# Hand-synchronised five-engine kernel for the whole recommendation tower: gathers, NOT/AND/OR field fusion in split float32r matmuls, and the top MLP with streamed weights

A Trainium2 kernel in raw Bass, reviewed for correctness before it was run.

## The reference

~~~python
import numpy as np
import jax
import jax.numpy as jnp
def _softmax(x, axis=-1):
    return jax.nn.softmax(x, axis=axis)
def _gelu(x):
    return jax.nn.gelu(x, approximate=True)
def _silu(x):
    return jax.nn.silu(x)
def _sigmoid(x):
    return jax.nn.sigmoid(x)
def _layernorm(x, axis=-1, eps=1e-05):
    m = jnp.mean(x, axis=axis, keepdims=True)
    v = jnp.var(x, axis=axis, keepdims=True)
    return (x - m) / jnp.sqrt(v + eps)
def _scatter_add(tgt, idx, src, axis=0):
    return tgt.at[idx].add(src)
def _segment_sum(src, seg, n):
    return jax.ops.segment_sum(src, seg, n)
kernel_name = 'mk_dlrm_tower_d1_rec_r8_51d1a9'
def setup_inputs(seed: int=0):
    np.random.seed(seed)
    _w = jnp.asarray
    def _rec_inputs():
        import jax
        import jax.numpy as jnp
        _tk = jax.random.key(seed)
        dense_ctx = jax.random.normal(jax.random.fold_in(_tk, 190), (512, 16), jnp.float32)
        ids = jnp.stack([jax.random.randint(jax.random.fold_in(_tk, 200 + f), (512,), 0, v, jnp.int32) for f, v in enumerate([1250, 1250, 1250, 1250, 12500, 1250, 1250, 1250])], axis=1)
        tbl_0 = 0.05 * jax.random.normal(jax.random.fold_in(_tk, 500 + 0), (1250, 1024), jnp.float32)
        tbl_1 = 0.05 * jax.random.normal(jax.random.fold_in(_tk, 500 + 1), (1250, 1024), jnp.float32)
        tbl_2 = 0.05 * jax.random.normal(jax.random.fold_in(_tk, 500 + 2), (1250, 1024), jnp.float32)
        tbl_3 = 0.05 * jax.random.normal(jax.random.fold_in(_tk, 500 + 3), (1250, 1024), jnp.float32)
        tbl_4 = 0.05 * jax.random.normal(jax.random.fold_in(_tk, 500 + 4), (12500, 1024), jnp.float32)
        tbl_5 = 0.05 * jax.random.normal(jax.random.fold_in(_tk, 500 + 5), (1250, 1024), jnp.float32)
        tbl_6 = 0.05 * jax.random.normal(jax.random.fold_in(_tk, 500 + 6), (1250, 1024), jnp.float32)
        tbl_7 = 0.05 * jax.random.normal(jax.random.fold_in(_tk, 500 + 7), (1250, 1024), jnp.float32)
        _rk = jax.random.fold_in(_tk, 7)
        W_top1 = 0.0310087 * jax.random.normal(jax.random.fold_in(_tk, 801), (1040, 512), jnp.float32)
        W_top2 = 0.0441942 * jax.random.normal(jax.random.fold_in(_tk, 802), (512, 256), jnp.float32)
        W_top3 = 0.0625 * jax.random.normal(jax.random.fold_in(_tk, 803), (256, 1), jnp.float32)
        b_top1 = jnp.zeros((512,), jnp.float32)
        b_top2 = jnp.zeros((256,), jnp.float32)
        return (dense_ctx, ids, tbl_0, tbl_1, tbl_2, tbl_3, tbl_4, tbl_5, tbl_6, tbl_7, W_top1, b_top1, W_top2, b_top2, W_top3)
    dense_ctx, ids, tbl_0, tbl_1, tbl_2, tbl_3, tbl_4, tbl_5, tbl_6, tbl_7, W_top1, b_top1, W_top2, b_top2, W_top3 = _rec_inputs()
    def _L0_rec_setup():
        import jax, jax.numpy as jnp
        import numpy as np
        B, F, H = (1024, 8, 1024)
        def _linear_params(key, fan_in, fan_out):
            kw, kb = jax.random.split(key)
            w = jax.random.normal(kw, (fan_in, fan_out), dtype=jnp.float32) * 0.02
            b = jax.random.normal(kb, (fan_out,), dtype=jnp.float32) * 0.02
            return (w, b)
        key = jax.random.key(seed)
        ks = jax.random.split(key, 7)
        field_vectors = jax.random.normal(ks[0], (B, F, H), dtype=jnp.float32)
        Wn1, bn1 = _linear_params(ks[1], H, H)
        Wn2, bn2 = _linear_params(ks[2], H, H)
        Wa1, ba1 = _linear_params(ks[3], 2 * H, H)
        Wa2, ba2 = _linear_params(ks[4], H, H)
        Wo1, bo1 = _linear_params(ks[5], 2 * H, H)
        Wo2, bo2 = _linear_params(ks[6], H, H)
        not_idx = jnp.array([2, 3], dtype=jnp.int64)
        and_pairs = jnp.array([[0, 1], [2, 3]], dtype=jnp.int64)
        or_pairs = jnp.array([[4, 5]], dtype=jnp.int64)
        return {'field_vectors': field_vectors, 'Wn1': Wn1, 'bn1': bn1, 'Wn2': Wn2, 'bn2': bn2, 'Wa1': Wa1, 'ba1': ba1, 'Wa2': Wa2, 'ba2': ba2, 'Wo1': Wo1, 'bo1': bo1, 'Wo2': Wo2, 'bo2': bo2, 'not_idx': not_idx, 'and_pairs': and_pairs, 'or_pairs': or_pairs}
    _L0_rec_all = _L0_rec_setup()
    _L0_rec_in = {k: v for k, v in _L0_rec_all.items() if k in ('Wn1', 'bn1', 'Wn2', 'bn2', 'Wa1', 'ba1', 'Wa2', 'ba2', 'Wo1', 'bo1', 'Wo2', 'bo2', 'not_idx', 'and_pairs', 'or_pairs')}
    del _L0_rec_all
    return {'dense_ctx': dense_ctx, 'ids': ids, 'tbl_0': tbl_0, 'tbl_1': tbl_1, 'tbl_2': tbl_2, 'tbl_3': tbl_3, 'tbl_4': tbl_4, 'tbl_5': tbl_5, 'tbl_6': tbl_6, 'tbl_7': tbl_7, 'W_top1': W_top1, 'b_top1': b_top1, 'W_top2': W_top2, 'b_top2': b_top2, 'W_top3': W_top3, 'L0_rec_Wn1': _L0_rec_in['Wn1'], 'L0_rec_bn1': _L0_rec_in['bn1'], 'L0_rec_Wn2': _L0_rec_in['Wn2'], 'L0_rec_bn2': _L0_rec_in['bn2'], 'L0_rec_Wa1': _L0_rec_in['Wa1'], 'L0_rec_ba1': _L0_rec_in['ba1'], 'L0_rec_Wa2': _L0_rec_in['Wa2'], 'L0_rec_ba2': _L0_rec_in['ba2'], 'L0_rec_Wo1': _L0_rec_in['Wo1'], 'L0_rec_bo1': _L0_rec_in['bo1'], 'L0_rec_Wo2': _L0_rec_in['Wo2'], 'L0_rec_bo2': _L0_rec_in['bo2'], 'L0_rec_not_idx': _L0_rec_in['not_idx'], 'L0_rec_and_pairs': _L0_rec_in['and_pairs'], 'L0_rec_or_pairs': _L0_rec_in['or_pairs']}
def reference(dense_ctx, ids, tbl_0, tbl_1, tbl_2, tbl_3, tbl_4, tbl_5, tbl_6, tbl_7, W_top1, b_top1, W_top2, b_top2, W_top3, L0_rec_Wn1, L0_rec_bn1, L0_rec_Wn2, L0_rec_bn2, L0_rec_Wa1, L0_rec_ba1, L0_rec_Wa2, L0_rec_ba2, L0_rec_Wo1, L0_rec_bo1, L0_rec_Wo2, L0_rec_bo2, L0_rec_not_idx, L0_rec_and_pairs, L0_rec_or_pairs):
    import jax
    import jax.numpy as jnp
    def _L0_rec_ref(field_vectors, Wn1, bn1, Wn2, bn2, Wa1, ba1, Wa2, ba2, Wo1, bo1, Wo2, bo2, not_idx, and_pairs, or_pairs):
        import jax, jax.numpy as jnp
        import numpy as np
        B, F, H = (1024, 8, 1024)
        def _linear_params(key, fan_in, fan_out):
            kw, kb = jax.random.split(key)
            w = jax.random.normal(kw, (fan_in, fan_out), dtype=jnp.float32) * 0.02
            b = jax.random.normal(kb, (fan_out,), dtype=jnp.float32) * 0.02
            return (w, b)
        num_fields = field_vectors.shape[1]
        x_not = jnp.take(field_vectors, not_idx, axis=1)
        t = jnp.tanh(jax.nn.relu(x_not @ Wn1 + bn1) @ Wn2 + bn2)
        iv = field_vectors.at[:, not_idx, :].set(t)
        def pair_fuse(pairs, W1, b1, W2, b2):
            v = jnp.concatenate([jnp.take(iv, pairs[:, 0], axis=1), jnp.take(iv, pairs[:, 1], axis=1)], axis=-1)
            return jax.nn.relu(v @ W1 + b1) @ W2 + b2
        and_out = pair_fuse(and_pairs, Wa1, ba1, Wa2, ba2)
        or_out = pair_fuse(or_pairs, Wo1, bo1, Wo2, bo2)
        processed = jnp.zeros((num_fields,), dtype=field_vectors.dtype).at[and_pairs.reshape(-1)].set(1.0).at[or_pairs.reshape(-1)].set(1.0)
        remaining = 1.0 - processed
        sum_res = and_out.sum(axis=1) + or_out.sum(axis=1) + jnp.einsum('bfh,f->bh', iv, remaining)
        count = and_pairs.shape[0] + or_pairs.shape[0] + remaining.sum()
        return sum_res / count
    e = jnp.stack([tbl_0[ids[:, 0]], tbl_1[ids[:, 1]], tbl_2[ids[:, 2]], tbl_3[ids[:, 3]], tbl_4[ids[:, 4]], tbl_5[ids[:, 5]], tbl_6[ids[:, 6]], tbl_7[ids[:, 7]]], axis=1)
    z = _L0_rec_ref(e, L0_rec_Wn1, L0_rec_bn1, L0_rec_Wn2, L0_rec_bn2, L0_rec_Wa1, L0_rec_ba1, L0_rec_Wa2, L0_rec_ba2, L0_rec_Wo1, L0_rec_bo1, L0_rec_Wo2, L0_rec_bo2, L0_rec_not_idx, L0_rec_and_pairs, L0_rec_or_pairs)
    z = z.reshape(z.shape[0], -1)
    h = jnp.concatenate([z, dense_ctx], axis=1)
    h = jnp.maximum(h @ W_top1 + b_top1, 0.0)
    h = jnp.maximum(h @ W_top2 + b_top2, 0.0)
    y = h @ W_top3
    return y
_drawn_inputs = setup_inputs
def setup_inputs(seed=0):
    import zlib
    import numpy as np
    out = dict(_drawn_inputs(seed))
    spreads = {'b_top1': (0.0, 0.1), 'b_top2': (0.0, 0.1)}
    factors = {'tbl_0': 4.417,
     'tbl_1': 4.463,
     'tbl_2': 8.0,
     'tbl_3': 8.0,
     'tbl_4': 4.546,
     'tbl_5': 4.671,
     'L0_rec_Wn1': 8.0,
     'L0_rec_bn1': 8.0,
     'L0_rec_Wn2': 8.0,
     'L0_rec_bn2': 8.0,
     'L0_rec_Wa1': 2.948,
     'L0_rec_ba1': 3.85,
     'L0_rec_Wo1': 3.478,
     'L0_rec_bo1': 8.0,
     'L0_rec_Wo2': 2.725}
    for name, (base, spread) in spreads.items():
        noise = np.random.default_rng([zlib.crc32(name.encode()), seed]).standard_normal(out[name].shape)
        drawn = base * np.exp(spread * noise) if base else spread * noise
        out[name] = jnp.asarray(drawn.astype(out[name].dtype))
    for name, factor in factors.items():
        out[name] = (out[name] * factor).astype(out[name].dtype)
    return out
~~~

## The kernel

A first version; none has passed the check yet.

The kernel runs the whole tower in one program: eight embedding fields are gathered, the NOT layers and three pair fusions are applied, the leftover fields are summed, and a three-layer top MLP finishes the job. Each fp32 matmul operand before the last layer is split into a high and a low float32r part, and three matmuls per product recover fp32-like accuracy. Weights stream through a two-slot raw buffer and a four-slot split buffer. Gathers, transposes, splits and matmuls overlap across the engines through counting semaphores, and SBUF areas are reused from phase to phase.

~~~python
from contextlib import ExitStack
import concourse.bass as bass
from concourse import mybir
ALU = mybir.AluOpType
ACT = mybir.ActivationFunctionType
AX = mybir.AxisListType
F32 = mybir.dt.float32
F32R = mybir.dt.float32r
I32 = mybir.dt.int32
P = 128
B = 512
H = 1024
KT = H // P
BT = B // P
NF = 8
NSLOT = 8
NPAIR = 3
HALF = H // 2
MB, TB = 4, 4
WR = 4
RR = 2
D1, D2 = 512, 256
KD = 16
S_N1, S_N2, S_PAIR, S_L2, S_T1, S_T2, S_T3 = 0, 16, 32, 80, 88, 92, 94
C_PAIR, C_L2, C_T1, C_T2 = 16, 64, 80, 84
N_CHUNK = 85
U_N1, U_REST, U_SLOT = 8, 16, 24
V_N1, V_N2, V_A1, V_A2, V_O1, V_O2, V_T1, V_T2, V_W3 = 0, 8, 16, 24, 32, 40, 48, 52, 54
NV = 56
SPLIT_AT = {0: 3, 3: 4, 4: 5, 7: 6}
A0_AT = (2, 3, 6, 7)
REST_AT = (3, 3, 2, 3, 3, 2, 0, 0)
def steps_of_not_chunk(c):
    layer, j = divmod(c, KT)
    return 16 * layer + j // 2 * 4 + j % 2 + 3
def program(nc, table, ids, fields, chunks, vectors, dense, w_dense, out, offsets):
    V = table.shape[0]
    chunk_rows = chunks.rearrange("c p n -> (c p) n")
    half_rows = table.rearrange("v (g c) -> (v g) c", g=2)
    with ExitStack() as ctx:
        base = (nc.sbuf_base + 63) // 64 * 64
        used = [base]
        def place(name, shape, dt, at=None):
            size = 4
            for n in shape[1:]:
                size *= n
            if at is None:
                at = used[0]
                used[0] += (size + 31) // 32 * 32
            return nc.alloc_sbuf_tensor_at(name, shape, dt, offset=at)
        SPLIT = 2 * KT * B * 4
        area = [used[0] + i * SPLIT for i in range(4)]
        used[0] += 4 * SPLIT
        at_a, at_b, at_c, at_d = area
        xs = [place("x0_split", [P, 2, KT, B], F32R, at_a), place("x1_split", [P, 2, KT, B], F32R, at_b)]
        us = [place("u0_split", [P, 2, KT, B], F32R, at_c), place("u1_split", [P, 2, KT, B], F32R, at_d)]
        not_out = place("not_out", [P, 2, KT, B], F32, at_a)
        slot_split = [place("slot_even", [P, 2, KT, B], F32R, at_b), place("slot_odd", [P, 2, KT, B], F32R, at_c)]
        or_split = place("or_split", [P, 2, KT, B], F32R, at_a)
        and_split = place("and_split", [P, 2, KT, B], F32R, at_b)
        z_split = place("z_split", [P, 2, KT, B], F32R, at_c)
        rows1 = place("rows_input1", [P, 2, BT, HALF], F32, at_d)
        partial = place("partial", [P, KT, B], F32, at_d)
        and_sum = place("and_sum", [P, KT, B], F32, at_d + SPLIT // 2)
        h1_split = place("h1_split", [P, 2, D1 // P, B], F32R, at_d)
        h2 = place("h2", [P, D2 // P, B], F32, at_d + SPLIT // 2)
        y = place("y", [1, B], F32, at_d + SPLIT // 2 + D2 // P * B * 4)
        at_rows = used[0]
        rows = place("rows", [P, 2, BT, HALF], F32)
        rest_ring = place("rest_ring", [P, 2, H], F32, at_rows)
        rest_acc = place("rest_acc", [P, 2, H], F32, at_rows + 2 * H * 4)
        dense_raw = place("dense_raw", [KD, B + D1], F32, at_rows)
        dense_split = place("dense_split", [KD, 2, B + D1], F32R, at_rows + (B + D1) * 4)
        z_add = place("z_add", [P, KT, B], F32)
        w_raw = place("w_raw", [P, RR, KT * P], F32)
        w_split = place("w_split", [P, WR, 2, KT * P], F32R)
        ident = place("ident", [P, P], F32)
        vec = place("vec", [P, NV], F32)
        z_bias = place("z_bias", [P, KT], F32)
        ids_sb = place("ids_sb", [P, BT, NF], I32)
        fields_i = place("fields_i", [P, NSLOT], I32)
        fields_f = place("fields_f", [P, NSLOT], F32)
        field_no = place("field_no", [P, NF], F32)
        offs = place("offs", [P, NF], F32)
        row_no = place("row_no", [P, BT, NF], F32)
        onehot = place("onehot", [P, NSLOT, NF], F32)
        picked = place("picked", [P, NSLOT, BT, NF], F32)
        slot_row = place("slot_row", [P, NSLOT, BT], F32)
        slot_idx = place("slot_idx", [P, NSLOT, 2, BT], I32)
        idx_now = place("idx_now", [P, 2, BT], I32)
        is_t0 = place("is_t0", [P, NSLOT], F32)
        is_t1 = place("is_t1", [P, NSLOT], F32)
        skip = place("skip", [P, NSLOT], F32)
        masks = place("masks", [P, NSLOT * 2], I32)
        mask_now = place("mask_now", [P, 2], I32)
        paired = place("paired", [P, NF], F32)
        notted = place("notted", [P, NF], F32)
        remain = place("remain", [P, NF], F32)
        w_row = place("w_row", [P, NF], F32)
        rest_row = place("rest_row", [P, BT, NF], F32)
        rest_idx = place("rest_idx", [P, BT, NF], I32)
        w_not = place("w_not", [P, 2, NF], F32)
        w_t = place("w_t", [P, 2], F32)
        not_same = place("not_same", [P, 1], F32)
        n_rest = place("n_rest", [P, 1], F32)
        inv_count = place("inv_count", [P, 1], F32)
        nc.sbuf_tensor("fence", [P, used[0] - nc.sbuf_base], mybir.dt.uint8).__enter__()
        acc = [ctx.enter_context(nc.psum_tensor(f"acc{i}", [P, B], F32)) for i in range(MB)]
        tps = [ctx.enter_context(nc.psum_tensor(f"tps{i}", [P, BT, P], F32)) for i in range(TB)]
        def sem(name):
            return ctx.enter_context(nc.semaphore(name))
        ids_in = sem("ids_in")
        vec_in = sem("vec_in")
        dense_in = sem("dense_in")
        raw_in = [sem(f"raw_in{i}") for i in range(RR)]
        w_hi = sem("w_hi")
        w_lo = sem("w_lo")
        consts_set = sem("consts_set")
        prep = sem("prep")
        idx_set = sem("idx_set")
        idx_copied = sem("idx_copied")
        rows_in = [sem(f"rows_in{g}") for g in range(2)]
        rows1_in = [sem(f"rows1_in{g}") for g in range(2)]
        rest_in = [sem(f"rest_in{r}") for r in range(2)]
        rest_summed = sem("rest_summed")
        tr_done = sem("tr_done")
        tr_free = [sem(f"tr_free{i}") for i in range(TB)]
        picked0 = sem("picked0")
        picked1 = sem("picked1")
        op_hi = sem("op_hi")
        mm_done = sem("mm_done")
        acc_free = [sem(f"acc_free{i}") for i in range(MB)]
        hid_hi = sem("hid_hi")
        t_added = sem("t_added")
        mask_set = sem("mask_set")
        sum_zeroed = sem("sum_zeroed")
        pair_in = sem("pair_in")
        and_hi = sem("and_hi")
        and_lo = sem("and_lo")
        or_hi = sem("or_hi")
        z_fin = sem("z_fin")
        z_in = sem("z_in")
        z_hi = sem("z_hi")
        dense_hi = sem("dense_hi")
        dense_lo = sem("dense_lo")
        h1_hi = sem("h1_hi")
        y_set = sem("y_set")
        stored = sem("stored")
        block = ctx.enter_context(nc.Block())
        @block.sync
        def _(sp):
            sp.dma_start(ids_sb[:], ids.rearrange("(t p) f -> p t f", p=P)).then_inc(ids_in, 16)
            sp.dma_start(fields_i[:], fields.partition_broadcast(P)).then_inc(ids_in, 16)
            def load(chunk, c, r, first=False):
                if not first:
                    sp.wait_ge(w_lo, c - 1)
                sp.dma_start(w_raw[:, r, :], chunk_rows[bass.ds(chunk * P, P), :]).then_inc(raw_in[r], 16)
            load(0, 0, 0, first=True)
            load(1, 1, 1, first=True)
            sp.dma_start(vec[:], vectors).then_inc(vec_in, 16)
            with sp.Fori(1, 16) as i:
                for r in range(RR):
                    load(i * 2 + r, i * 2 + r, r)
            with sp.Fori(16, 40) as i:
                for r in range(RR):
                    load(i * 2 + (r - 16), i * 2 + r, r)
            sp.wait_ge(tr_done, U_SLOT + 6 * KT)
            sp.dma_start(dense_raw[:, 0:B], dense).then_inc(dense_in, 16)
            sp.dma_start(dense_raw[:, B:B + D1], w_dense).then_inc(dense_in, 16)
            for c in range(80, N_CHUNK):
                load(c - 16, c, c % RR)
            sp.wait_ge(y_set, 1)
            sp.dma_start(out.rearrange("b o -> o b"), y[:]).then_inc(stored, 16)
            sp.wait_ge(stored, 16)
        @block.gpsimd
        def _(pool):
            for f in range(NF):
                pool.memset(offs[:, f:f + 1], float(offsets[f]))
                pool.memset(field_no[:, f:f + 1], float(f))
            pool.memset(ident[:], 0.0).then_inc(consts_set, 1)
            pool.wait_ge(consts_set, 1)
            pool.affine_select(out=ident[:], in_=ident[:], compare_op=ALU.not_equal, fill=1.0, base=0,
                               pattern=[[-1, P]], channel_multiplier=1).then_inc(consts_set, 1)
            def gather(dst, src, idx, landed):
                pool.indirect_dma_start(dst, None, src, bass.IndirectOffsetOnAxis(ap=idx, axis=0),
                                        bounds_check=src.shape[0] - 1, oob_is_err=False).then_inc(landed, 16)
            pool.wait_ge(idx_set, 1)
            for g in range(2):
                for t in range(BT):
                    gather(rows[:, g, t, :], half_rows, slot_idx[:, 0, g, t:t + 1], rows_in[g])
            for g in range(2):
                for t in range(BT):
                    gather(rows1[:, g, t, :], half_rows, slot_idx[:, 1, g, t:t + 1], rows1_in[g])
            pool.wait_ge(idx_set, 2)
            pool.wait_ge(tr_done, KT)
            for n in range(BT * NF):
                if n >= 2:
                    pool.wait_ge(rest_summed, n - 1)
                gather(rest_ring[:, n % 2, :], table, rest_idx[:, n // NF, n % NF:n % NF + 1], rest_in[n % 2])
            pool.wait_ge(tr_done, U_SLOT)
            for g in range(2):
                for t in range(BT):
                    gather(rows[:, g, t, :], half_rows, slot_idx[:, 2, g, t:t + 1], rows_in[g])
            pool.wait_ge(mm_done, S_PAIR)
            pool.memset(and_sum[:], 0.0).then_inc(sum_zeroed, 1)
            with pool.Fori(1, 6) as s:
                for g in range(2):
                    pool.wait_ge(tr_done, s * KT + (U_SLOT - KT + 4 * g + 4))
                    pool.tensor_copy(idx_now[:, g, :], slot_idx[:].rearrange("p s g t -> p (s g t)")[
                        :, bass.ds(s * (2 * BT) + (4 + g) * BT, BT)]).then_inc(idx_copied, 1)
                    pool.wait_ge(idx_copied, s * 2 + (g - 1))
                    for t in range(BT):
                        gather(rows[:, g, t, :], half_rows, idx_now[:, g, t:t + 1], rows_in[g])
        @block.tensor
        def _(pe):
            def unit(src, bank, h):
                for t in range(BT):
                    c = h % 4 * P
                    ins = pe.transpose(tps[bank][:, t, :], src[:, h // 4, t, c:c + P], ident[:])
                ins.then_inc(tr_done, 1)
            def slot_unit(s, h, bank):
                if bank == 0:
                    pe.wait_ge(rows_in[h // 4], s * 64 + 128)
                pe.wait_ge(tr_free[bank], s * 2 + (U_SLOT + h) // 4)
                unit(rows, bank, h)
            def product(bank, w, x, k, wk, start, stop):
                lhs = [w_split[:, w, p, wk * P:(wk + 1) * P] for p in range(2)]
                for n, (a, b) in enumerate(((0, 0), (1, 0), (0, 1))):
                    ins = pe.matmul(acc[bank][:], lhs[a], x[:, b, k, :], start=start and n == 0, stop=stop and n == 2)
                return ins
            pe.wait_ge(consts_set, 2)
            for n in range(U_REST):
                if n % 4 == 0:
                    pe.wait_ge((rows_in if n < KT else rows1_in)[n // 4 % 2], 64)
                if n >= 4:
                    pe.wait_ge(tr_free[n % 4], n // 4)
                unit(rows if n < KT else rows1, n % 4, n % KT)
            with pe.Fori(0, 2) as hh:
                for u in range(8):
                    f, c = u % 4 // 2, u // 4 * 2 + u % 2
                    if u in (4, 7):
                        r = u // 6
                        pe.wait_ge(rest_summed, hh * 16 + 8 * (r + 1))
                        for q in range(2):
                            bank = 2 * r + q
                            pe.wait_ge(tr_free[bank], hh + U_REST // 4)
                            for h in range(4):
                                ins = pe.transpose(tps[bank][:, h, :], rest_acc[:, r, (4 * q + h) * P:(4 * q + h + 1) * P], ident[:])
                            ins.then_inc(tr_done, 1)
                    pe.wait_ge(tr_free[TB - 1], 2 * (f + 1))
                    pe.wait_ge(w_lo, hh * 4 + (c + 1))
                    pe.wait_ge(acc_free[u % 4], hh * 2 + u // 4)
                    for k in range(KT):
                        ins = product(u % 4, c, xs[f], k, k, k == 0, k == KT - 1)
                    ins.then_inc(mm_done, 1)
            for g in range(16):
                u, f, c = g % 8, g % 4 // 2, g % 8 // 4 * 2 + g % 2
                if u in A0_AT:
                    slot_unit(0, g // 8 * 4 + A0_AT.index(u), A0_AT.index(u))
                pe.wait_ge(acc_free[1 + 2 * f], 4)
                pe.wait_ge(w_lo, KT + g // 8 * 4 + c + 1)
                pe.wait_ge(acc_free[u % MB], (S_N2 + g) // MB)
                for k in range(KT):
                    ins = product(u % MB, c, us[f], k, k, k == 0, k == KT - 1)
                ins.then_inc(mm_done, 1)
            def slot_steps(s, par, build):
                for h in range(KT):
                    if build:
                        slot_unit(s + 1, h, h % 4)
                    pe.wait_ge(w_lo, s * KT + (C_PAIR + h + 1))
                    pe.wait_ge(acc_free[h % 4], s * 2 + (S_PAIR + h) // 4)
                    for k in range(KT):
                        if h == 0 and k in (0, 6, 7):
                            n = U_SLOT + max(k, 5)
                            pe.wait_ge(tr_free[n % TB], s * 2 + (n // TB + 1))
                        ins = product(h % 4, h % 4, slot_split[par], k, k, k == 0, k == KT - 1)
                    ins.then_inc(mm_done, 1)
            with pe.Fori(0, 2) as i:
                slot_steps(i * 2, 0, True)
                slot_steps(i * 2 + 1, 1, True)
            slot_steps(4, 0, True)
            slot_steps(5, 1, False)
            with pe.Fori(0, 2) as hh:
                for u in range(4):
                    pe.wait_ge(acc_free[u], hh + S_L2 // 4)
                    for part, x in enumerate((and_split, or_split)):
                        w = 2 * u + part
                        pe.wait_ge(w_lo, hh * 8 + (C_L2 + w + 1))
                        for k in range(KT):
                            if part == 0 and k == 0:
                                pe.wait_ge(and_lo, KT)
                            if part == 1 and k in (0, KT - 1):
                                pe.wait_ge(acc_free[2 + k // (KT - 1)], S_L2 // MB)
                            ins = product(u, w % 4, x, k, k, part + k == 0, part == 1 and k == KT - 1)
                    ins.then_inc(mm_done, 1)
            for j in range(D1 // P):
                pe.wait_ge(w_lo, C_T1 + j + 1)
                pe.wait_ge(acc_free[j], (S_T1 + j) // 4)
                pe.wait_ge(acc_free[2], S_T1 // MB)
                for k in range(KT - 1):
                    product(j, j, z_split, k, k, k == 0, False)
            pe.wait_ge(dense_lo, 1)
            pe.wait_ge(acc_free[3], S_T1 // MB)
            for j in range(D1 // P):
                product(j, j, z_split, KT - 1, KT - 1, False, False)
                for n, (a, b) in enumerate(((0, 0), (1, 0), (0, 1))):
                    ins = pe.matmul(acc[j][:], dense_split[:, a, B + j * P:B + (j + 1) * P], dense_split[:, b, 0:B],
                                    start=False, stop=n == 2)
                ins.then_inc(mm_done, 1)
            K2 = D1 // P
            pe.wait_ge(w_lo, C_T2 + 1)
            for j in range(D2 // P):
                pe.wait_ge(acc_free[j], (S_T2 + j) // 4)
                pe.wait_ge(acc_free[2], S_T2 // MB)
                for k in range(K2 - 1):
                    product(j, C_T2 % WR, h1_split, k, j * K2 + k, k == 0, False)
            pe.wait_ge(acc_free[3], S_T2 // MB)
            for j in range(D2 // P):
                product(j, C_T2 % WR, h1_split, K2 - 1, j * K2 + K2 - 1, False, True).then_inc(mm_done, 1)
            pe.wait_ge(vec_in, 16)
            pe.wait_ge(acc_free[2], (S_T3) // 4)
            for k in range(D2 // P):
                pe.wait_ge(acc_free[k], S_T2 // MB + 1)
                ins = pe.matmul(acc[2][0:1, :], vec[:, V_W3 + k:V_W3 + k + 1], h2[:, k, :], start=k == 0, stop=k == D2 // P - 1)
            ins.then_inc(mm_done, 1)
        @block.scalar
        def _(act):
            def weights_hi(r, rw, landed, steps=None):
                act.wait_ge(raw_in[rw], landed)
                if steps is not None:
                    act.wait_ge(mm_done, steps)
                act.copy(w_split[:, r, 0, :], w_raw[:, rw, :]).then_inc(w_hi, 1)
            def chunk_hi(c, steps=None):
                weights_hi(c % WR, c % RR, 16 * (c // RR + 1), steps)
            def slot_chunk_hi(s, h):
                weights_hi((h + 3) % WR, (h + 3) % RR, s * 64 + 16 * ((C_PAIR + h + 3) // RR + 1),
                           s * KT + (S_PAIR + h))
            def operand_hi(dst, h):
                act.copy(dst[:, 0, h, :], tps[h % TB][:].rearrange("p t b -> p (t b)")).then_inc(op_hi, 1)
            for c in range(3):
                chunk_hi(c)
            for n in range(2 * KT):
                act.wait_ge(tr_done, n + 1)
                operand_hi(xs[n // KT], n % KT)
            act.wait_ge(vec_in, 16)
            for g in range(16):
                u, f, j = g % 8, g % 4 // 2, g // 4 * 2 + g % 2
                if u in SPLIT_AT:
                    c = g // 8 * 4 + SPLIT_AT[u]
                    chunk_hi(c, steps_of_not_chunk(c - WR) if c >= WR else None)
                if u in (4, 7):
                    t = g // 8 * 2 + u // 6
                    for q in range(2):
                        n = U_REST + 2 * t + q
                        act.wait_ge(tr_done, n + 1)
                        act.copy(z_add[:, 4 * q:4 * q + 4, t * P:(t + 1) * P], tps[n % TB][:]).then_inc(tr_free[n % TB], 1)
                act.wait_ge(mm_done, g + 1)
                bias = vec[:, V_N1 + j:V_N1 + j + 1]
                act.activation(us[f][:, 0, j, :], acc[g % MB][:], ACT.Relu, bias=bias)
                act.activation(acc[g % MB][:], acc[g % MB][:], ACT.Relu, bias=bias).then_inc(hid_hi, 1)
            for g in range(16):
                u, f, j = g % 8, g % 4 // 2, g // 4 * 2 + g % 2
                if u in SPLIT_AT:
                    c = KT + g // 8 * 4 + SPLIT_AT[u]
                    chunk_hi(c, steps_of_not_chunk(c - WR))
                act.wait_ge(mm_done, S_N2 + g + 1)
                act.activation(not_out[:, f, j, :], acc[g % MB][:], ACT.Tanh,
                               bias=vec[:, V_N2 + j:V_N2 + j + 1]).then_inc(acc_free[g % MB], 1)
                if u in A0_AT:
                    h = g // 8 * 4 + A0_AT.index(u)
                    act.wait_ge(picked1, h + 1)
                    operand_hi(slot_split[0], h)
            def first_operand(s, bias_at):
                for h in range(KT):
                    slot_chunk_hi(s, h)
                    act.wait_ge(picked1, s * KT + (KT + h + 1))
                    operand_hi(slot_split[1], h)
                    act.wait_ge(mm_done, s * KT + (S_PAIR + h + 1))
                    act.activation(partial[:, h, :], acc[h % MB][:], ACT.Identity,
                                   bias=vec[:, bias_at + h:bias_at + h + 1]).then_inc(acc_free[h % MB], 1)
            with act.Fori(0, 2) as i:
                first_operand(i * 2, V_A1)
                for h in range(KT):
                    slot_chunk_hi(i * 2 + 1, h)
                    act.wait_ge(picked1, i * (2 * KT) + (2 * KT + h + 1))
                    operand_hi(slot_split[0], h)
            first_operand(4, V_O1)
            act.wait_ge(mm_done, S_PAIR + 5 * KT)
            act.wait_ge(acc_free[MB - 1], (S_PAIR + 4 * KT) // MB)
            for h in range(KT):
                if h < KT - 1:
                    slot_chunk_hi(5, h)
                act.copy(and_split[:, 0, h, :], and_sum[:, h, :]).then_inc(and_hi, 1)
                act.wait_ge(pair_in, 2 * KT + h + 1)
                act.activation(or_split[:, 0, h, :], acc[h % MB][:], ACT.Relu).then_inc(or_hi, 1)
            for j in range(KT):
                for c in (C_L2 + 2 + 2 * j, C_L2 + 3 + 2 * j):
                    chunk_hi(c, S_L2 + j)
                if j == 4:
                    act.wait_ge(dense_in, 32)
                    act.copy(dense_split[:, 0, :], dense_raw[:]).then_inc(dense_hi, 1)
                act.wait_ge(z_in, j + 1)
                act.copy(z_split[:, 0, j, :], acc[j % MB][:]).then_inc(z_hi, 1)
            for c in (C_T1 + 2, C_T1 + 3):
                chunk_hi(c, S_T1)
            chunk_hi(C_T2, S_T1 + 1)
            for j in range(D1 // P):
                act.wait_ge(mm_done, S_T1 + j + 1)
                bias = vec[:, V_T1 + j:V_T1 + j + 1]
                act.activation(h1_split[:, 0, j, :], acc[j][:], ACT.Relu, bias=bias)
                act.activation(acc[j][:], acc[j][:], ACT.Relu, bias=bias).then_inc(h1_hi, 1)
            for j in range(D2 // P):
                act.wait_ge(mm_done, S_T2 + j + 1)
                act.activation(h2[:, j, :], acc[j][:], ACT.Relu,
                               bias=vec[:, V_T2 + j:V_T2 + j + 1]).then_inc(acc_free[j], 1)
        @block.vector
        def _(dve):
            links = [0]
            def link(ins):
                links[0] += 1
                ins.then_inc(prep, 1)
                dve.wait_ge(prep, links[0])
            def cols(ap, n, *shape):
                return ap.broadcast_to([P, *shape]) if n is None else ap
            dve.wait_ge(consts_set, 1)
            dve.wait_ge(ids_in, 32)
            dve.tensor_copy(fields_f[:], fields_i[:])
            link(dve.tensor_tensor(row_no[:], ids_sb[:], offs[:].unsqueeze(1).broadcast_to([P, BT, NF]), ALU.add))
            link(dve.tensor_tensor(onehot[:], fields_f[:].unsqueeze(2).broadcast_to([P, NSLOT, NF]),
                                   field_no[:].unsqueeze(1).broadcast_to([P, NSLOT, NF]), ALU.is_equal))
            dve.tensor_scalar(is_t0[:], fields_f[:], fields_f[:, 0:1], None, ALU.is_equal)
            dve.tensor_scalar(is_t1[:], fields_f[:], fields_f[:, 1:2], None, ALU.is_equal)
            link(dve.tensor_tensor(picked[:], onehot[:].unsqueeze(2).broadcast_to([P, NSLOT, BT, NF]),
                                   row_no[:].unsqueeze(1).broadcast_to([P, NSLOT, BT, NF]), ALU.mult))
            dve.tensor_reduce(slot_row[:], picked[:], AX.X, ALU.add)
            link(dve.tensor_tensor(skip[:], is_t0[:], is_t1[:], ALU.max))
            link(dve.memset(skip[:, 0:2], 0.0))
            link(dve.scalar_tensor_tensor(out=slot_row[:], in0=skip[:].unsqueeze(2).broadcast_to([P, NSLOT, BT]),
                                          scalar=float(V), in1=slot_row[:], op0=ALU.mult, op1=ALU.add))
            dve.tensor_scalar(slot_idx[:, :, 0, :], slot_row[:], 2.0, None, ALU.mult)
            dve.tensor_scalar(slot_idx[:, :, 1, :], slot_row[:], 2.0, 1.0, ALU.mult, ALU.add).then_inc(idx_set, 1)
            def lo_of_weights(r, rw, made):
                dve.wait_ge(w_hi, made)
                dve.tensor_tensor(w_split[:, r, 1, :], w_raw[:, rw, :], w_split[:, r, 0, :].bitcast(F32),
                                  ALU.subtract).then_inc(w_lo, 1)
            def chunk_lo(c):
                lo_of_weights(c % WR, c % RR, c + 1)
            def slot_chunk_lo(s, h):
                lo_of_weights((h + 3) % WR, (h + 3) % RR, s * KT + (C_PAIR + h + 4))
            for c in range(3):
                chunk_lo(c)
            dve.tensor_reduce(paired[:], onehot[:, 2:NSLOT, :].rearrange("p s f -> p f s"), AX.X, ALU.max)
            link(dve.tensor_tensor(notted[:], onehot[:, 0, :], onehot[:, 1, :], ALU.max))
            link(dve.tensor_scalar(remain[:], paired[:], -1.0, 1.0, ALU.mult, ALU.add))
            dve.tensor_reduce(n_rest[:], remain[:], AX.X, ALU.add)
            link(dve.tensor_tensor(w_row[:], remain[:], notted[:], ALU.is_gt))
            link(dve.tensor_scalar(rest_row[:].rearrange("p t f -> p f t"),
                                   w_row[:].unsqueeze(2).broadcast_to([P, NF, BT]), -float(V), float(V), ALU.mult, ALU.add))
            dve.tensor_tensor(rest_idx[:], rest_row[:], row_no[:], ALU.add).then_inc(idx_set, 1)
            dve.tensor_scalar(not_same[:], is_t0[:, 1:2], -1.0, 1.0, ALU.mult, ALU.add)
            link(dve.tensor_tensor(w_not[:], onehot[:, 0:2, :], remain[:].unsqueeze(1).broadcast_to([P, 2, NF]), ALU.mult))
            link(dve.tensor_reduce(w_t[:], w_not[:], AX.X, ALU.add))
            dve.tensor_scalar(w_t[:, 1:2], w_t[:, 1:2], not_same[:, 0:1], None, ALU.mult)
            link(dve.tensor_scalar(n_rest[:], n_rest[:], float(NPAIR), None, ALU.add))
            link(dve.reciprocal(inv_count[:], n_rest[:]))
            dve.wait_ge(vec_in, 16)
            link(dve.scalar_tensor_tensor(out=z_bias[:], in0=vec[:, V_A2:V_A2 + KT], scalar=2.0,
                                          in1=vec[:, V_O2:V_O2 + KT], op0=ALU.mult, op1=ALU.add))
            link(dve.tensor_scalar(z_bias[:], z_bias[:], inv_count[:, 0:1], None, ALU.mult))
            dve.tensor_copy(masks[:].rearrange("p (s m) -> p s m", m=2)[:, :, 0], is_t0[:])
            link(dve.tensor_copy(masks[:].rearrange("p (s m) -> p s m", m=2)[:, :, 1], is_t1[:]))
            def operand_lo(dst, h, made):
                bank = tps[h % TB][:].rearrange("p t b -> p (t b)")
                dve.wait_ge(op_hi, made)
                dve.tensor_tensor(dst[:, 1, h, :], bank, dst[:, 0, h, :].bitcast(F32), ALU.subtract)\
                    .then_inc(tr_free[h % TB], 1)
            for n in range(2 * KT):
                operand_lo(xs[n // KT], n % KT, n + 1)
            n = 0
            for g in range(16):
                u, f, j = g % 8, g % 4 // 2, g // 4 * 2 + g % 2
                if u in SPLIT_AT:
                    chunk_lo(g // 8 * 4 + SPLIT_AT[u])
                for _ in range(REST_AT[u]):
                    t, fld = divmod(n, NF)
                    add = rest_acc[:, t % 2, :]
                    if fld == 0 and t >= 2:
                        dve.wait_ge(tr_done, U_REST + 2 * (t - 1))
                    dve.wait_ge(rest_in[n % 2], 16 * (n // 2 + 1))
                    if fld == 0:
                        ins = dve.tensor_scalar(add, rest_ring[:, n % 2, :], w_row[:, fld:fld + 1], None, ALU.mult)
                    else:
                        dve.wait_ge(rest_summed, n)
                        ins = dve.scalar_tensor_tensor(out=add, in0=rest_ring[:, n % 2, :], scalar=w_row[:, fld:fld + 1],
                                                       in1=add, op0=ALU.mult, op1=ALU.add)
                    ins.then_inc(rest_summed, 1)
                    n += 1
                dve.wait_ge(hid_hi, g + 1)
                dve.tensor_tensor(us[f][:, 1, j, :], acc[g % MB][:], us[f][:, 0, j, :].bitcast(F32), ALU.subtract)\
                    .then_inc(acc_free[g % MB], 1)
            def pick(m, h, so_far):
                bank = tps[h % TB][:].rearrange("p t b -> p (t b)")
                dve.copy_predicated(bank, mask_now[:, m:m + 1].broadcast_to([P, B]), not_out[:, m, h, :])\
                    .then_inc((picked0, picked1)[m], 1)
                if m == 0:
                    dve.wait_ge(picked0, so_far)
            def set_masks(s):
                dve.tensor_copy(mask_now[:], masks[:, bass.ds(s * 2 + 4, 2)]).then_inc(mask_set, 1)
                dve.wait_ge(mask_set, s + 1)
            dve.wait_ge(tr_free[TB - 1], U_SLOT // TB)
            set_masks(0)
            for g in range(16):
                u, f, j = g % 8, g % 4 // 2, g // 4 * 2 + g % 2
                if u in SPLIT_AT:
                    chunk_lo(KT + g // 8 * 4 + SPLIT_AT[u])
                dve.wait_ge(acc_free[g % MB], (S_N2 + g) // MB + 1)
                if u in A0_AT:
                    h = g // 8 * 4 + A0_AT.index(u)
                    dve.wait_ge(tr_done, U_SLOT + h + 1)
                    pick(0, h, h + 1)
                    pick(1, h, h + 1)
                if f == 1:
                    dve.wait_ge(t_added, g - 1)
                dve.scalar_tensor_tensor(out=z_add[:, j, :], in0=not_out[:, f, j, :], scalar=w_t[:, f:f + 1],
                                         in1=z_add[:, j, :], op0=ALU.mult, op1=ALU.add).then_inc(t_added, 1)
                if u in A0_AT:
                    operand_lo(slot_split[0], h, 2 * KT + h + 1)
            def build(s, dst, h):
                dve.wait_ge(tr_done, s * KT + (U_SLOT + h + 1))
                pick(0, h, s * KT + (h + 1))
                pick(1, h, None)
                slot_chunk_lo(s - 1, h)
                operand_lo(dst, h, s * KT + (2 * KT + h + 1))
            def add_partial(s, h):
                dve.wait_ge(mm_done, s * KT + (S_PAIR + h + 1))
                dve.wait_ge(acc_free[h % MB], s * 2 + ((S_PAIR - KT + h) // MB + 1))
                dve.tensor_tensor(acc[h % MB][:], acc[h % MB][:], partial[:, h, :], ALU.add).then_inc(pair_in, 1)
            with dve.Fori(0, 2) as i:
                set_masks(i * 2 + 1)
                for h in range(KT):
                    build(i * 2 + 1, slot_split[1], h)
                dve.wait_ge(sum_zeroed, 1)
                set_masks(i * 2 + 2)
                for h in range(KT):
                    build(i * 2 + 2, slot_split[0], h)
                    add_partial(i * 2 + 1, h)
                    dve.wait_ge(pair_in, i * KT + (h + 1))
                    dve.scalar_tensor_tensor(out=and_sum[:, h, :], in0=acc[h % MB][:], scalar=0.0,
                                             in1=and_sum[:, h, :], op0=ALU.max, op1=ALU.add)\
                        .then_inc(acc_free[h % MB], 1)
            set_masks(5)
            for h in range(KT):
                build(5, slot_split[1], h)
            for h in range(KT):
                if h < KT - 1:
                    slot_chunk_lo(5, h)
                dve.wait_ge(and_hi, h + 1)
                dve.tensor_tensor(and_split[:, 1, h, :], and_sum[:, h, :], and_split[:, 0, h, :].bitcast(F32),
                                  ALU.subtract).then_inc(and_lo, 1)
                dve.wait_ge(t_added, 2 * KT)
                dve.tensor_scalar(z_add[:, h, :], z_add[:, h, :], inv_count[:, 0:1], z_bias[:, h:h + 1],
                                  ALU.mult, ALU.add).then_inc(z_fin, 1)
                add_partial(5, h)
                dve.wait_ge(or_hi, h + 1)
                dve.scalar_tensor_tensor(out=or_split[:, 1, h, :], in0=acc[h % MB][:], scalar=0.0,
                                         in1=or_split[:, 0, h, :].bitcast(F32), op0=ALU.max, op1=ALU.subtract)\
                    .then_inc(acc_free[h % MB], 1)
            for j in range(KT):
                for c in (C_L2 + 2 + 2 * j, C_L2 + 3 + 2 * j):
                    chunk_lo(c)
                if j == 4:
                    dve.wait_ge(dense_hi, 1)
                    dve.tensor_tensor(dense_split[:, 1, :], dense_raw[:], dense_split[:, 0, :].bitcast(F32),
                                      ALU.subtract).then_inc(dense_lo, 1)
                dve.wait_ge(z_fin, j + 1)
                dve.wait_ge(mm_done, S_L2 + j + 1)
                dve.scalar_tensor_tensor(out=acc[j % MB][:], in0=acc[j % MB][:], scalar=inv_count[:, 0:1],
                                         in1=z_add[:, j, :], op0=ALU.mult, op1=ALU.add).then_inc(z_in, 1)
                dve.wait_ge(z_hi, j + 1)
                dve.tensor_tensor(z_split[:, 1, j, :], acc[j % MB][:], z_split[:, 0, j, :].bitcast(F32),
                                  ALU.subtract).then_inc(acc_free[j % MB], 1)
            for c in (C_T1 + 2, C_T1 + 3, C_T2):
                chunk_lo(c)
            for j in range(D1 // P):
                dve.wait_ge(h1_hi, j + 1)
                dve.tensor_tensor(h1_split[:, 1, j, :], acc[j][:], h1_split[:, 0, j, :].bitcast(F32),
                                  ALU.subtract).then_inc(acc_free[j], 1)
            dve.wait_ge(mm_done, S_T3 + 1)
            dve.tensor_copy(y[:], acc[2][0:1, :]).then_inc(y_set, 1)
def kernel(**inputs):
    import numpy as np
    import concourse.bacc as bacc
    from concourse.bass_utils import run_bass_kernel_spmd
    def chunked(w):
        k, n = w.shape
        return w.reshape(k // P, P, n // P, P).transpose(2, 1, 0, 3).reshape(n // P, P, k)
    def columns(v):
        return v.reshape(-1, P).T
    a = {n: np.asarray(v) for n, v in inputs.items()}
    tables = [a[f"tbl_{f}"] for f in range(NF)]
    sizes = [t.shape[0] for t in tables]
    offsets = [sum(sizes[:f]) for f in range(NF)]
    r = {n: a["L0_rec_" + n] for n in ("Wn1", "bn1", "Wn2", "bn2", "Wa1", "ba1", "Wa2", "ba2", "Wo1", "bo1", "Wo2", "bo2")}
    second = np.stack([chunked(r["Wa2"]), chunked(r["Wo2"])], axis=1).reshape(2 * KT, P, H)
    top2 = chunked(a["W_top2"])
    chunks = np.concatenate([
        chunked(r["Wn1"]), chunked(r["Wn2"]),
        chunked(r["Wa1"][:H]), chunked(r["Wa1"][H:]), chunked(r["Wo1"][:H]), chunked(r["Wo1"][H:]),
        second, chunked(a["W_top1"][:H]), top2.transpose(1, 0, 2).reshape(1, P, H)])
    vectors = np.concatenate([columns(v) for v in (
        r["bn1"], r["bn2"], r["ba1"], r["ba2"], r["bo1"], r["bo2"], a["b_top1"], a["b_top2"], a["W_top3"][:, 0])], axis=1)
    fields = np.concatenate([a["L0_rec_not_idx"], a["L0_rec_and_pairs"].reshape(-1), a["L0_rec_or_pairs"].reshape(-1)])
    arrays = {
        "table": np.concatenate(tables), "ids": a["ids"], "fields": fields, "chunks": chunks, "vectors": vectors,
        "dense": a["dense_ctx"].T, "w_dense": a["W_top1"][H:],
    }
    nc = bacc.Bacc("TRN2", target_bir_lowering=False, num_devices=1)
    arrays = {n: np.ascontiguousarray(v) for n, v in arrays.items()}
    args = [nc.dram_tensor(n, v.shape, mybir.dt.from_np(v.dtype), kind="ExternalInput").ap() for n, v in arrays.items()]
    out = nc.dram_tensor("out", (B, 1), F32, kind="ExternalOutput").ap()
    program(nc, *args, out, offsets)
    return run_bass_kernel_spmd(nc, [arrays], core_ids=[0]).results[0]["out"]
~~~

## The check

The check is the build for the chip, then a run in the instruction-level simulator with its race detector on. The run must end, and the outputs must be finite and agree with the reference within bounds. The ways it can end:

A. it passes
B. a data race: two accesses to the same memory (SBUF, PSUM or DRAM) that nothing orders, a PSUM bank conflict among them
C. a semaphore race: a wait that different increments can meet, or an increment or clear that is not ordered with a wait and can change what the wait sees
D. deadlock or hang: instructions wait on each other for ever, whether the build finds the cycle, the simulator stops, or the run times out
E. NaN or inf turns up in an output or on the way
F. wrong values: finite, but they differ from the reference by more than the check allows
G. a read of memory that was never written or still holds another tile's data, or an access out of bounds
H. the build refuses the kernel: no space, an operand or instruction that the hardware rules do not allow, or a check of the builder such as low-precision accumulation
I. the chip stops the program with an error

## The review, before the run

**Weight ring, loads.** Chunk `c` lands in `w_raw[c % 2]` after `sp.wait_ge(w_lo, c - 1)`, so chunk `c-2` has been fully split. The loops load c = 2..31 from chunk c, then c = 32..79 from c-16 (Wa1 repeated), then 80..84. This matches the host concatenation.

**Weight ring, splits.** `w_split[c % 4]` is guarded by `mm_done`. `steps_of_not_chunk` gives the last of the two field steps. `slot_chunk_hi` waits for `s*8 + 32 + h`, the step that used chunk c-4. Both are correct.

**acc banks.** Step n uses bank n % 4 and waits for n//4 frees. N1 frees from DVE, N2 from ACT, even slots from ACT and odd slots from DVE. PE orders the different incrementers. By L2 each bank has 4+4+12 = 20 frees, as waited.

**tps banks.** There are 16 input units, 8 rest units and 48 slot units. ACT frees the rest units and DVE the others. The waits `U_REST//4 + hh` and `s*2 + (U_SLOT+h)//4` agree.

**Aliased areas.**
- `not_out` over `xs[0]`, `slot_split[0]` over `xs[1]`, and `us[1]` over `rows1` are all written after an `mm_done` that follows the last reader.
- `and_sum` is cleared after `mm_done` 32.
- `partial` is rewritten only after `acc_free` proves that `add_partial` read it.
- `idx_now` is rewritten only after the transposes that consumed its gathers.

**Skipped gathers.** Row numbers at or past V leave old, finite row data. That data is multiplied by zero in the rest sum or replaced by `copy_predicated`. `rest_ring` lies over bytes that slot 0's gather wrote, so no NaN is read.

**Same-engine hazards on DVE.** `link`, `picked0`, `rest_summed`, `pair_in`, `mask_set`, `t_added` and `z_fin` cover dependent pairs, and waits on ACT's `op_hi` and `z_hi` cover others.

**DMA semaphores.** Waits take the full total (64 for four gathers, 32 for pairs). Each ring slot has one transfer in flight.

**Space.** 128 KiB of areas, 72 KiB of rows, z_add and weight buffers, and about 4 KiB of small tensors come to roughly 204 KiB. The Trainium skill's SBUF page puts the usable size at about 208 KiB. It is tight but should fit.

**Least trusted place: the dense load during L2.** SP issues it in program order after the `sp.Fori(16, 40)` loop, whose last loads are chunks 78 and 79. Those wait for `w_lo >= 77` and `w_lo >= 78`. Only then come `sp.wait_ge(tr_done, ...)` and the two `dense_in` DMAs.

On ACT, L2 iteration `j` first splits chunks `C_L2 + 2 + 2*j` and `C_L2 + 3 + 2*j`. At `j == 4` these are chunks 74 and 75. ACT then runs `act.wait_ge(dense_in, 32)`. DVE does `chunk_lo(74)` and `chunk_lo(75)`, then `dve.wait_ge(dense_hi, 1)`.

Count `w_lo` at that point:
- 3 initial chunks
- 8 in N1
- 8 in N2
- 40 in the builds for slots 1 to 5
- 7 in the slot 5 loop
- 10 for j = 0..4

The total is 76. SP can issue load 77 (needs 76) but stops at load 78 (needs 77). Chunk 76, the next increment, is split only at j = 5.

So SP waits for DVE's 77th `w_lo`, DVE waits for ACT's `dense_hi`, and ACT waits for `dense_in`, which SP has not issued. PE does not break the cycle: it finishes steps 84 and 85 and then waits for `w_lo >= 77` for chunk 76. No other code increments `w_lo`, `dense_hi` or `dense_in`.

At `j == 5` the count would be 78 and load 79 would pass, so the wait sits one iteration too early. The cycle depends on no timing and no input data.

**Numerics.** The three-term split and the count of 5 look right, but the run does not reach the output.

An earlier stop remains possible from a builder rule or a strict same-engine race check, such as ACT's in-place PSUM Relu after its first read.

A 2%, B 5%, C 2%, D 84%, E 1%, F 1%, G 1%, H 3%, I 1%

Forecast: D

## The result

The version deadlocked.

~~~text
DeadlockException: Deadlock detected!
simulate(): machine quiescent with 8 timeline(s) still parked — deadlock:
  core 0 I-2473: parked on SemWait { wait: SyncWait { sync_type: semaphore, id: 106, ant_name: Some("w_lo"), wait_mode: sem_ge_reg, wait_value: None, wait_reg: Some("PE_tmp_2470") }, receive_overhead_ns: 12 }
  core 0 I-3290: parked on SemWait { wait: SyncWait { sync_type: semaphore, id: 102, ant_name: Some("dense_in"), wait_mode: sem_ge_imm, wait_value: Some(32), wait_reg: None }, receive_overhead_ns: 8 }
  core 0 I-3292: parked on DeviceAcquire { device: Engine { engine: Activation, component: WAIT_STAGE }, role: OTHER, parts: DeviceParts { mask: 65535, mode: 0 } }
  core 0 I-3294: parked on DeviceAcquire { device: Engine { engine: Activation, component: WAIT_STAGE }, role: OTHER, parts: DeviceParts { mask: 65535, mode: 0 } }
  core 0 I-4233: parked on SemWait { wait: SyncWait { sync_type: semaphore, id: 142, ant_name: Some("dense_hi"), wait_mode: sem_ge_imm, wait_value: Some(1), wait_reg: None }, receive_overhead_ns: 7 }
  core 0 I-4235: parked on DeviceAcquire { device: Engine { engine: DVE, component: WAIT_STAGE }, role: OTHER, parts: DeviceParts { mask: 65535, mode: 0 } }
  core 0 I-4296: parked on SemWait { wait: SyncWait { sync_type: semaphore, id: 96, ant_name: Some("barrier_Pool_Activation_PE_DVE_SP_gather"), wait_mode: sem_ge_imm, wait_value: Some(4), wait_reg: None }, receive_overhead_ns: 8 }
  core 0 I-4302: parked on SemWait { wait: SyncWait { sync_type: semaphore, id: 106, ant_name: Some("w_lo"), wait_mode: sem_ge_reg, wait_value: None, wait_reg: Some("SP_tmp_147") }, receive_overhead_ns: 0 }
  Core 0: DVE waits for ACT, ACT waits for SP, SP waits for DVE.
  The program has branches, so an instruction said to be still to come may never run.
  Core 0: DVE is stuck at I-4233 (TensorTensor, kernel.py:573): dense_hi (Sem142) is 0 and must be >= 1. ACT I-3290 (TensorCopy, kernel.py:401) would add 1, but ACT is stuck at it.
  Core 0: ACT is stuck at I-3290 (TensorCopy, kernel.py:401): dense_in (Sem102) is 0 and must be >= 32. SP I-172 (DMACopy, kernel.py:168) would add 16, but comes 6 instructions after I-4302, where SP is stuck; 1 more instruction would add to it.
  Core 0: SP is stuck at I-4302 (FusedRegOps, just before kernel.py:157): w_lo (Sem106) is 76 and must be >= 77. DVE I-4240 (TensorTensor, kernel.py:444) would add 1, but comes 4 instructions after I-4233, where DVE is stuck; 8 more instructions would add to it.
[cut]
~~~

## The repair

A later version passed the same check. Against the failing version:

~~~diff
--- before.py
+++ after.py
@@ -87,7 +87,6 @@
         picked = place("picked", [P, NSLOT, BT, NF], F32)
         slot_row = place("slot_row", [P, NSLOT, BT], F32)
         slot_idx = place("slot_idx", [P, NSLOT, 2, BT], I32)
-        idx_now = place("idx_now", [P, 2, BT], I32)
         is_t0 = place("is_t0", [P, NSLOT], F32)
         is_t1 = place("is_t1", [P, NSLOT], F32)
         skip = place("skip", [P, NSLOT], F32)
@@ -118,7 +117,6 @@
         consts_set = sem("consts_set")
         prep = sem("prep")
         idx_set = sem("idx_set")
-        idx_copied = sem("idx_copied")
         rows_in = [sem(f"rows_in{g}") for g in range(2)]
         rows1_in = [sem(f"rows1_in{g}") for g in range(2)]
         rest_in = [sem(f"rest_in{r}") for r in range(2)]
@@ -164,9 +162,6 @@
             with sp.Fori(16, 40) as i:
                 for r in range(RR):
                     load(i * 2 + (r - 16), i * 2 + r, r)
-            sp.wait_ge(tr_done, U_SLOT + 6 * KT)
-            sp.dma_start(dense_raw[:, 0:B], dense).then_inc(dense_in, 16)
-            sp.dma_start(dense_raw[:, B:B + D1], w_dense).then_inc(dense_in, 16)
             for c in range(80, N_CHUNK):
                 load(c - 16, c, c % RR)
             sp.wait_ge(y_set, 1)
@@ -198,19 +193,18 @@
                     pool.wait_ge(rest_summed, n - 1)
                 gather(rest_ring[:, n % 2, :], table, rest_idx[:, n // NF, n % NF:n % NF + 1], rest_in[n % 2])
             pool.wait_ge(tr_done, U_SLOT)
-            for g in range(2):
-                for t in range(BT):
-                    gather(rows[:, g, t, :], half_rows, slot_idx[:, 2, g, t:t + 1], rows_in[g])
-            pool.wait_ge(mm_done, S_PAIR)
-            pool.memset(and_sum[:], 0.0).then_inc(sum_zeroed, 1)
-            with pool.Fori(1, 6) as s:
+            for s in range(2 * NPAIR):
                 for g in range(2):
-                    pool.wait_ge(tr_done, s * KT + (U_SLOT - KT + 4 * g + 4))
-                    pool.tensor_copy(idx_now[:, g, :], slot_idx[:].rearrange("p s g t -> p (s g t)")[
-                        :, bass.ds(s * (2 * BT) + (4 + g) * BT, BT)]).then_inc(idx_copied, 1)
-                    pool.wait_ge(idx_copied, s * 2 + (g - 1))
+                    if s >= 1:
+                        pool.wait_ge(tr_done, U_SLOT + (s - 1) * KT + 4 * (g + 1))
                     for t in range(BT):
-                        gather(rows[:, g, t, :], half_rows, idx_now[:, g, t:t + 1], rows_in[g])
+                        gather(rows[:, g, t, :], half_rows, slot_idx[:, 2 + s, g, t:t + 1], rows_in[g])
+                if s == 0:
+                    pool.wait_ge(mm_done, S_PAIR)
+                    pool.memset(and_sum[:], 0.0).then_inc(sum_zeroed, 1)
+            pool.wait_ge(tr_done, U_SLOT + 6 * KT)
+            pool.dma_start(dense_raw[:, 0:B], dense).then_inc(dense_in, 16)
+            pool.dma_start(dense_raw[:, B:B + D1], w_dense).then_inc(dense_in, 16)
         @block.tensor
         def _(pe):
             def unit(src, bank, h):
@@ -235,24 +229,24 @@
                 if n >= 4:
                     pe.wait_ge(tr_free[n % 4], n // 4)
                 unit(rows if n < KT else rows1, n % 4, n % KT)
-            with pe.Fori(0, 2) as hh:
-                for u in range(8):
-                    f, c = u % 4 // 2, u // 4 * 2 + u % 2
-                    if u in (4, 7):
-                        r = u // 6
-                        pe.wait_ge(rest_summed, hh * 16 + 8 * (r + 1))
-                        for q in range(2):
-                            bank = 2 * r + q
-                            pe.wait_ge(tr_free[bank], hh + U_REST // 4)
-                            for h in range(4):
-                                ins = pe.transpose(tps[bank][:, h, :], rest_acc[:, r, (4 * q + h) * P:(4 * q + h + 1) * P], ident[:])
-                            ins.then_inc(tr_done, 1)
-                    pe.wait_ge(tr_free[TB - 1], 2 * (f + 1))
-                    pe.wait_ge(w_lo, hh * 4 + (c + 1))
-                    pe.wait_ge(acc_free[u % 4], hh * 2 + u // 4)
-                    for k in range(KT):
-                        ins = product(u % 4, c, xs[f], k, k, k == 0, k == KT - 1)
-                    ins.then_inc(mm_done, 1)
+            for g in range(16):
+                u, f, c = g % 8, g % 4 // 2, g % 8 // 4 * 2 + g % 2
+                if u in (4, 7):
+                    t = g // 8 * 2 + u // 6
+                    pe.wait_ge(rest_summed, NF * (t + 1))
+                    for q in range(2):
+                        n = U_REST + 2 * t + q
+                        pe.wait_ge(tr_free[n % TB], n // TB)
+                        for h in range(4):
+                            ins = pe.transpose(tps[n % TB][:, h, :], rest_acc[:, t % 2, (4 * q + h) * P:(4 * q + h + 1) * P], ident[:])
+                        ins.then_inc(tr_done, 1)
+                pe.wait_ge(tr_free[TB - 1], 2 * (f + 1))
+                pe.wait_ge(w_lo, g // 8 * 4 + c + 1)
+                if g >= MB:
+                    pe.wait_ge(acc_free[g % MB], g // MB)
+                for k in range(KT):
+                    ins = product(g % MB, c, xs[f], k, k, k == 0, k == KT - 1)
+                ins.then_inc(mm_done, 1)
             for g in range(16):
                 u, f, c = g % 8, g % 4 // 2, g % 8 // 4 * 2 + g % 2
                 if u in A0_AT:
@@ -505,7 +499,7 @@
                 if m == 0:
                     dve.wait_ge(picked0, so_far)
             def set_masks(s):
-                dve.tensor_copy(mask_now[:], masks[:, bass.ds(s * 2 + 4, 2)]).then_inc(mask_set, 1)
+                dve.tensor_copy(mask_now[:], masks[:, 2 * s + 4:2 * s + 6]).then_inc(mask_set, 1)
                 dve.wait_ge(mask_set, s + 1)
             dve.wait_ge(tr_free[TB - 1], U_SLOT // TB)
             set_masks(0)
@@ -535,7 +529,7 @@
                 dve.wait_ge(mm_done, s * KT + (S_PAIR + h + 1))
                 dve.wait_ge(acc_free[h % MB], s * 2 + ((S_PAIR - KT + h) // MB + 1))
                 dve.tensor_tensor(acc[h % MB][:], acc[h % MB][:], partial[:, h, :], ALU.add).then_inc(pair_in, 1)
-            with dve.Fori(0, 2) as i:
+            for i in range(2):
                 set_masks(i * 2 + 1)
                 for h in range(KT):
                     build(i * 2 + 1, slot_split[1], h)
~~~

## Which parts matter

Each of these was run through the same check:

- the repair without its part at lines 90 to 90 (from `idx_now = place("idx_now", [P, 2, BT], I32)`) of the failing version: passed the check
- the repair without its part at lines 121 to 121 (from `idx_copied = sem("idx_copied")`) of the failing version: passed the check
- the repair without its part at lines 238 to 255 (from `with pe.Fori(0, 2) as hh:`) of the failing version: passed the check
- the repair without its part at lines 508 to 538 (from `dve.tensor_copy(mask_now[:], masks[:, bass.ds(s * 2 + 4, 2)]).then_inc`) of the failing version: passed the check
- only the part of the repair at lines 167 to 169 (from `sp.wait_ge(tr_done, U_SLOT + 6 * KT)`) of the failing version: deadlocked, as before
- only the part of the repair at lines 238 to 255 (from `with pe.Fori(0, 2) as hh:`) of the failing version: deadlocked, as before

## Why

The fault is where the dense load sits in SP's program compared with where ACT and DVE consume it.

**SP, in code order.** The loop `with sp.Fori(16, 40) as i:` issues chunk loads 32 to 79. Each load first does `sp.wait_ge(w_lo, c - 1)`. After the loop come `sp.wait_ge(tr_done, U_SLOT + 6 * KT)` and the two `sp.dma_start(dense_raw...)` calls that feed `dense_in`. So the dense load stands behind load 78 (trip i = 39, r = 0, needing `w_lo` 77) and load 79 (r = 1, needing 78).

**ACT, in code order.** In the second-layer loop, iteration `j` first splits chunks `C_L2 + 2 + 2 * j` and `C_L2 + 3 + 2 * j`. At `j == 4` these are chunks 74 and 75. Next comes `act.wait_ge(dense_in, 32)`, then the copy that raises `dense_hi`. Chunk 76 is split at j = 5.

**DVE, in code order.** At `j == 4` it runs `chunk_lo` for 74 and 75, then `dve.wait_ge(dense_hi, 1)`. `chunk_lo(76)` comes at j = 5.

At that point `w_lo` is 3 + 8 + 8 + 40 + 7 + 10 = 76: the initial chunks, the two NOT layers, the builds for slots 1 to 5, the slot 5 tail, and j = 0..4. Load 77 passes with 76, and load 78 does not. The tool says the same: "w_lo (Sem106) is 76 and must be >= 77", with the dense DMACopy "6 instructions after" the place where SP is stuck.

The cycle follows. SP waits for DVE's 77th `w_lo`. DVE, ahead of that increment, waits for `dense_hi`. ACT, ahead of that increment, waits for `dense_in`, which only SP's later code raises.

PE is also parked on `w_lo`. By the code, its next need is chunk 76, which is 77 again. It is a victim of the cycle and not part of it.

**What the repair does.** It deletes the wait and both dense loads from SP and puts them at the end of the Pool program, behind the same `tr_done` wait. Pool's program there has no `w_lo` wait, so `dense_in` can be raised while `w_lo` stands at 76. ACT and DVE then reach j = 5, and loads 78 and 79 follow.

This is a cure: the dense load no longer stands behind the waits for `w_lo` 77 and 78. Guarding the `rows` bytes that `dense_raw` overlays is still done by `tr_done` reaching 72.

**What the runs decide.** The repair still passed when any one of four parts was left out: the removal of the `idx_now` placement, the removal of the `idx_copied` semaphore, the unrolled PE loop, or the unrolled `dve.Fori` with its static mask slice. No one of those four is needed on its own; leaving out several together is not run.

Deleting the SP lines alone still deadlocked. By the code, nothing then raises `dense_in` at all. The unrolled PE loop alone also deadlocked.

**What is not settled.** The Pool part holds both the new dense loads and the unrolled gather loop, and no run separates them. By the code the gather loop plays no part in the cycle, but keeping `pool.Fori` with the dense loads moved is not run.

A smaller repair would leave the loads on SP and change `if j == 4` to `if j == 5` on both ACT and DVE. The count is then 78, which lets load 79 and so the dense loads issue. That is also not run.

## On a chip

It would hang on a chip too, because the cycle is made only of semaphore waits in fixed program order and depends on neither timing nor data. This rests on the code and on the Trainium skill's "Debugging Trainium Hangs", which names an unsatisfiable set of semaphore waits as a cause of hangs; no chip run is shown.

## The review in hindsight

The review was right, and the step that decided it was adding up `w_lo` over every contributor up to ACT's `j == 4` and setting the total beside SP's queue: "SP can issue load 77 (needs 76) but stops at load 78 (needs 77)." The tool reports the same 76 and 77 and the same three engines in the same ring. It also placed PE as stopped at `w_lo >= 77` without being able to break the cycle; the tool shows PE parked on `w_lo`, and the value 77 follows from the code.

Its diagnosis, "the wait sits one iteration too early", points to a different repair from the one shown. The later version moved the load to another engine. The review's alternative follows from its count but is not run. The reserve it kept for an earlier stop, such as ACT's in-place PSUM Relu, did not come true.

## What to carry to other kernels

When a one-off DMA shares an in-order queue with a throttled stream of loads, list the waits queued ahead of it. Then count whether each can be met before the consumer first blocks on that DMA. Here the stream's throttle was fed by the very engines that waited for the one-off load, so its place in the queue closed a cycle. Moving such a load to a queue without that throttle removes that edge; the wait guarding the reused memory must move with it, and the waits ahead of it in the new queue need the same count. Deleting it from the old queue without issuing it elsewhere still deadlocked.
